# Two graph-attention layers with residual norms and an MLP, batched

A Trainium2 kernel in Tile, and a series of changes to it. Each change is traced through the code, then its result is given.

Two Python generators, `layer0` and `layer1`, emit the two layers for each batch entry, and a loop picks which one to step next by comparing progress and estimated readiness. Deferred work such as `values0`, `turn_sources`, `divide0`, `after0`, `heads_out` and `finish1` is entered in `chains` by `begin`; `advance` resumes a chain when its needs are ready on the estimated clocks, and `complete` forces it to its end. The kernel enters `tc.manual_schedule` for PE, Activation, DVE and Pool, so the order in which instructions are emitted is the order on those queues. Tiles come from `Ring` objects: before a slot is taken again, `settle` completes every chain, except one already in `running`, registered as a user of the tile that held it, and `bank0` hands out the two accumulator banks `acc0` and `acc1`. The constant tiles, `apart` among them, are outside the rings, so only emission order protects them.

## The inputs

The reference program's inputs, by name, type and shape:

~~~text
x: float32 [16, 1024, 256]
adj: int32 [16, 1024, 1024]
L0_gnn_W: float32 [4, 256, 64]
L0_gnn_a_src: float32 [4, 5, 64]
L0_gnn_a_dst: float32 [4, 5, 64]
L0_gnn_bias: float32 [4, 64]
L0_gnn_ln_gamma: float32 [4, 64]
L0_gnn_ln_beta: float32 [4, 64]
L1_gnn_gamma1: float32 [256]
L1_gnn_beta1: float32 [256]
L1_gnn_gamma2: float32 [256]
L1_gnn_beta2: float32 [256]
L1_gnn_W1: float32 [256, 1024]
L1_gnn_b1: float32 [1024]
L1_gnn_W2: float32 [1024, 256]
L1_gnn_b2: float32 [256]
~~~

## The kernel

This version passes the check below. Parts that the changes do not touch are left out, as marked.

~~~python
import math
from contextlib import ExitStack
import concourse.bass as bass
import concourse.tile as tile
from concourse import mybir
from concourse._compat import with_exitstack
from concourse.masks import make_identity
F32 = mybir.dt.float32
BF16 = mybir.dt.bfloat16
I32 = mybir.dt.int32
U8 = mybir.dt.uint8
AF = mybir.ActivationFunctionType
OP = mybir.AluOpType
PSUM = bass.MemoryType.PSUM
P = 128
NEG0 = -1e9
NEG1 = -1e30
EPS_HEAD = 1e-6
EPS = 1e-5
LOW = 1e-30
HIGH = 1e20
class Engine:
    def __init__(self, pace, name):
        self.pace, self.name = pace, name
    def __getattr__(self, op):
        method = getattr(getattr(self.pace.nc, self.name), op)
        def call(*args, **kwargs):
            self.pace.enter(self.name, op, args, kwargs)
            return method(*args, **kwargs)
        return call
class Ring:
    def __init__(self, pace, pool, bufs):
        self.pace, self.pool, self.bufs, self.taken = pace, pool, bufs, {}
    def tile(self, shape, dtype, name):
        taken = self.taken.setdefault(name, [])
        if len(taken) >= self.bufs:
            self.pace.settle(taken[-self.bufs])
        t = self.pool.tile(shape, dtype, name=name)
        self.pace.born(t.tensor.name)
        self.pace.read[t.tensor.name] = self.ready(name)
        taken.append(t.tensor.name)
        return t
    def ready(self, name, count=1):
        taken = self.taken.get(name, [])
        return max([self.pace.through(t) for t in taken[-self.bufs :][:count] if len(taken) >= self.bufs] + [0.0])
class Pace:
    LATENCY = {"tensor": 0.2, "scalar": 0.2, "vector": 0.12, "gpsimd": 0.2, "sync": 4.0}
    def __init__(self, nc):
        self.nc = nc
        self.free = dict.fromkeys(self.LATENCY, 0.0)
        self.written, self.read = {}, {}
        self.array = self.table = None
        self.born = self.settle = lambda tile: None
        for name in self.LATENCY:
            setattr(self, name, Engine(self, name))
    def __getattr__(self, name):
        return getattr(self.nc, name)
    def through(self, tile):
        return max(self.written.get(tile, 0.0), self.read.get(tile, 0.0))
    def now(self):
        return self.free["tensor"]
    def cost(self, engine, op, aps, kwargs):
        n = max(a.free_size() for a in aps)
        if engine == "tensor":
            double = aps[1].dtype == F32
            if op == "transpose":
                array, t = (P, P), 0.107 if double else 0.054
            else:
                array = aps[1].shape[0], aps[1].free_size()
                t = aps[0].free_size() * (4 if double else 1) / 2400 * (array[0] / P) * (max(array[1], 32) / P)
            if array != self.array:
                self.array, t = array, t + 0.1
            return t
        if engine == "scalar":
            t = 0.0
            func = next((a for a in kwargs.values() if a in (AF.Exp, AF.Gelu)), None)
            if func is not None and func != self.table:
                self.table, t = func, 1.28
            if "accum_out" in kwargs:
                t += 0.2
            if n <= 8:
                return t + 0.1
            return t + (0.13 + n / 1450 if aps[1].space == PSUM else 0.2 + n / 1050)
        if engine == "vector":
            return 0.17 if n <= 16 else 0.075 + n / 960
# ... lines 86 to 123 left out
):
    nc = Pace(tc.nc)
    B, N, D = x.shape
    H0, _, HO = w0.shape
    T = a_src.shape[2]
    DFF = w1.shape[1]
    H1 = 8
    HD = D // H1
    NB = N // P
    DC = D // P
    FC = DFF // P
    HALF = 512
    NH = N // HALF
    BPH = HALF // P
    Q = 32
    TILE = 64
    PAIR = 2
    GB = 2
    QUAD = 4
# ... lines 143 to 146 left out
    const = ctx.enter_context(tc.tile_pool(name="const", bufs=1))
    def ring(name, bufs, **kwargs):
        return Ring(nc, ctx.enter_context(tc.tile_pool(name=name, bufs=bufs, **kwargs)), bufs)
# ... lines 150 to 154 left out
    E = mybir.EngineType
    ctx.enter_context(tc.manual_schedule(engines={E.PE, E.Activation, E.DVE, E.Pool}))
    ident = const.tile([P, P], F32, name="ident")
    make_identity(nc.nc, ident)
    identb = const.tile([P, P], BF16, name="identb")
    nc.vector.tensor_copy(identb, ident)
    spread = const.tile([P, P], F32, name="spread")
# ... lines 162 to 164 left out
    unit = const.tile([P, Q], F32, name="unit")
    nc.vector.memset(unit, 0.0)
    nc.vector.memset(unit[:, 0:1], 1.0)
    mhalf = const.tile([P, BPH * H0], F32, name="mhalf")
    nc.vector.memset(mhalf, -0.5)
    NR = NB * (H1 + 2 * H0)
    okr = const.tile([P, NR], F32, name="okr")
    nc.vector.memset(okr, 1.0)
    shift_c = const.tile([P, 1], F32, name="shift_c")
    nc.vector.memset(shift_c, NEAR0)
    types = const.tile([P, B * NB], F32, name="types")
    w0e = const.tile([P, DC, D + 2 * H0], F32, name="w0e")
# ... lines 177 to 179 left out
    apart = [const.tile([P, H0, Q], F32, name=f"apart{g}") for g in range(GB)]
# ... lines 181 to 183 left out
    at = one.tile([P, 3, PAIR, HO, T], F32, name="v0")
    vectors = [at[:, i, :, :, :] for i in range(3)] + [one.tile([P, PAIR, HO, T], F32, name="xl")]
# ... lines 186 to 195 left out
    def rows(queue, src, name):
        t = const.tile([P, D], F32, name=name)
        queue.dma_start(t, bass.AP(tensor=src.tensor, offset=src.offset, ap=[[0, P], [1, D]]))
        return t
    bias0_r = rows(nc.scalar, bias0, "bias0_r")
    for i, (_, _, dst) in enumerate(terms):
        for c in range(DC):
            t = two.tile([P, H0, HO], F32, name="z")
# ... lines 204 to 211 left out
    lng0_r, lnb0_r, b2_r = [
        const.tile([P, D], F32, name=name) for name in ("lng0_r", "lnb0_r", "b2_r")
    ]
    g1_c, be1_c, g2_c, be2_c = [const.tile([P, DC], F32, name=name) for name in ("g1_c", "be1_c", "g2_c", "be2_c")]
    w1_sb = const.tile([P, DC, DFF], F32, name="w1_sb")
    w2_sb = const.tile([P, FC, D], F32, name="w2_sb")
    b1_sb = const.tile([P, FC], F32, name="b1_sb")
    def at_time(t):
        return lambda: t
    def later_weights():
        for t, src in ((lng0_r, lng0), (lnb0_r, lnb0), (b2_r, b2)):
# ... lines 223 to 225 left out
        nc.sync.dma_start(b1_sb, b1.rearrange("c p -> p c"))
        yield "tensor", at_time(nc.now() + 6.0)
        nc.sync.dma_start(w1_sb, w1.rearrange("(c p) f -> p c f", p=P))
        nc.sync.dma_start(w2_sb, w2.rearrange("(c p) d -> p c d", p=P))
        yield "tensor", at_time(nc.now() + 24.0)
        pb = ps_o.tile([P, FC], F32, name="po")
        for f in range(FC):
# ... lines 233 to 244 left out
    def power(src, n, name):
        r = small.tile([P, n], F32, name=name)
        nc.gpsimd.tensor_tensor(r, src, mhalf[:, :n], op=OP.pow)
        return r
    def statistics(src, mv):
        st = small.tile([P, 6], F32, name="st")
        nc.vector.bn_stats(st, src)
        nc.vector.bn_aggr(mv, st)
    def minus_mean(mean, r, n):
        t = small.tile([P, n], F32, name=f"t{n}")
        nc.vector.scalar_tensor_tensor(t, mean, -1.0, r, op0=OP.mult, op1=OP.mult)
        return t
    def scale_shift(dst, src, t, r, n):
        for g in range(n):
            nc.scalar.activation(dst[:, g, :], src[:, g, :], AF.Identity, bias=t[:, g : g + 1], scale=r[:, g : g + 1])
    banks0 = [{"busy": False, "readers": [], "taken": i} for i in range(2)]
    def bank0(shape, dtype=F32):
        i = min((i for i in range(2) if not banks0[i]["busy"]), key=lambda i: banks0[i]["taken"])
        for chain in banks0[i]["readers"]:
            complete(chain)
        banks0[i].update(readers=[], taken=1 + max(bank["taken"] for bank in banks0))
        return ps_a.tile(shape, dtype, f"acc{i}"), banks0[i]
    def bank0_ready():
        return min(ps_a.ready(f"acc{i}") for i in range(2) if not banks0[i]["busy"])
    def side_ready():
        return bank0_ready() if place[1][1] < ATTN1 else ps_s.ready("ps")
    def side_bank(shape):
        if place[1][1] < ATTN1:
            return bank0(shape)[0]
        return ps_s.tile(shape, F32, name="ps")
    def transpose_rows(dst, src, scale=None, shift=None):
# ... lines 276 to 280 left out
        if scale is None:
            nc.scalar.copy(dst, pt)
        else:
            for c in range(DC):
                nc.scalar.activation(
                    dst[:, c, :], pt[:, c, :], AF.Identity, bias=shift[:, c : c + 1], scale=scale[:, c : c + 1]
                )
    chains = []
    def when(needs):
        return max([n() if callable(n) else nc.written.get(n.tensor.name, 0.0) for n in needs] + [0.0])
    running, users = [], {}
    def uses(chain, tile):
        users.setdefault(tile, []).append(chain)
    def born(tile):
        if running:
            uses(running[-1], tile)
    def settle(tile):
        for chain in users.pop(tile, []):
            if chain not in running:
                complete(chain)
    nc.born, nc.settle = born, settle
    def begin(chain, engine, *needs):
        for n in needs:
            if not callable(n):
                uses(chain, n.tensor.name)
        chains.append([chain, engine, needs])
    def run(item):
        running.append(item[0])
        step = next(item[0], None)
        running.pop()
        if step is None:
            chains.remove(item)
        else:
            item[1:] = step[0], step[1:]
    def advance():
        for _ in range(2):
            for item in list(chains):
                if item in chains and when(item[2]) <= max(nc.now(), nc.free[item[1]]):
                    run(item)
    def waits(chain):
        return any(item[0] is chain for item in chains)
    def complete(chain):
        for item in list(chains):
            if item[0] is chain:
                while item in chains:
                    run(item)
    def load_x(t, b, k, count):
        nc.sync.dma_start(t, x[b, k * P : (k + count) * P, :].rearrange("(g p) d -> p g d", p=P))
    adj_blocks = {}
    x_blocks = {}
    def load_adj(i):
        b, k = divmod(i, NB)
        if b < B:
            ak = adj_blocks[i] = three.tile([P, N], BF16, name="ak")
            nc.gpsimd.dma_start(ak, adj[b, k * P : (k + 1) * P, :])
    def load_blocks(i):
        b, k = divmod(i, NB // GB)
        if b < B:
            xk = x_blocks[i] = two.tile([P, GB, D], F32, name="xk")
            load_x(xk, b, k * GB, GB)
    def prepare(b, hb, esr, v0, dinv, mask):
        def turn_mask(k):
            i = b * NB + k
            ak = adj_blocks.pop(i)
            pt, _ = bank0([P, NB, P], BF16)
            for j in range(NB):
                nc.tensor.transpose(pt[:, j, :], ak[:, j * P : (j + 1) * P], identb)
            nc.scalar.activation(
                mask[k // BPH][:, :, k % BPH * P : (k % BPH + 1) * P],
                pt,
                AF.Square,
                bias=shift_c,
                scale=-(NEAR0 + NEAR1),
                accum_out=types[:, i : i + 1],
            )
            load_adj(i + 3)
        turning, scaling = [], []
        for k in range(0, NB, GB):
            i = b * (NB // GB) + k // GB
            load_blocks(i + 1)
            xk = x_blocks.pop(i)
            xT = one.tile([P, DC, GB * P], F32, name="xT")
            transpose_rows(xT, xk)
            yield 0.45, bank0_ready
            turn_mask(k)
            yield 0.5, bank0_ready, xT
            if k % BPH == 0:
                finish_norms(b - 1, k // BPH)
                hb.append(one.tile([P, BPH, D], F32, name=f"hb{k // BPH}"))
            for g in range(GB):
                if g == 0:
                    for chain in turning:
                        complete(chain)
                ph, _ = bank0([P, D + 2 * H0])
                for c in range(DC):
                    nc.tensor.matmul(ph, xT[:, c, g * P : (g + 1) * P], w0e[:, c, :], start=c == 0, stop=c == DC - 1)
                nc.scalar.copy(apart[g][:, :, 0], ph[:, D + H0 : D + 2 * H0])
                nc.scalar.activation(v0[:, k + g, :, HO], ph[:, D : D + H0], AF.Exp)
                nc.scalar.activation(dinv[:, k + g, :], ph[:, D : D + H0], AF.Exp, scale=-0.99)
                scaling.append(values0(v0[:, k + g, :, :], ph))
                begin(scaling[-1], "vector", ph)
                nc.scalar.copy(hb[-1][:, (k + g) % BPH, :], ph[:, 0:D])
                yield 0.9, bank0_ready
                if g == 0:
                    turn_mask(k + 1)
                    yield 0.5, bank0_ready, xT
            turning.append(turn_sources(esr[:, k * P : (k + GB) * P]))
            begin(turning[-1], "tensor", bank0_ready, *apart)
        for chain in turning + scaling:
            complete(chain)
    def turn_sources(dst):
        es, _ = bank0([P, GB, P])
        for g in range(GB):
            nc.tensor.transpose(es[:, g, :], apart[g].rearrange("p h q -> p (h q)"), ident)
        nc.scalar.copy(dst, es.rearrange("p g q -> p (g q)"))
        yield from ()
    def values0(v, ph):
        t = two.tile([P, H0, HO], F32, name="z")
        nc.vector.tensor_add(t.rearrange("p h e -> p (h e)"), ph[:, 0:D], bias0_r)
        nc.vector.tensor_mul(v[:, :, 0:HO], t, v[:, :, HO : HO + 1].to_broadcast([P, H0, HO]))
        yield from ()
    def attention0(b, hb, v0, esr, dinv, factors, mask, rinv):
        groups = [(n, pair) for n in range(NH) for pair in range(H0 // PAIR)]
        steps = [(n, hd, j4) for n in range(NH) for hd in range(H0) for j4 in range(0, NB, 4)]
        def spread_factor(n, pair):
            cb = two.tile([P, PAIR, HALF], F32, name="cb")
            pbs = [ps_s.tile([P, HALF], F32, name="ps") for _ in range(PAIR)]
            for e in range(PAIR):
                q = slice((pair * PAIR + e) * Q, (pair * PAIR + e + 1) * Q)
                nc.tensor.matmul(pbs[e], spread[q, :], esr[q, n * HALF : (n + 1) * HALF], start=True, stop=True)
            for e in range(PAIR):
                nc.scalar.activation(cb[:, e, :], pbs[e], AF.Exp, scale=0.99)
            return cb
        def weights(n, hd, j4):
            ps = []
            cb = cbs[n, hd // PAIR]
            for j2 in (j4, j4 + 2):
                p = four.tile([P, 2, HALF], F32, name="p0")
# ... lines 419 to 429 left out
        def products(ps, hd, j4, av):
            for i in range(4):
                for q in range(BPH):
                    for at in range(0, P, TILE):
                        nc.tensor.matmul(
                            av[at : at + TILE, q, :],
                            ps[i // 2][:, i % 2, q * P + at : q * P + at + TILE],
                            v0[:, j4 + i, hd, :],
                            start=j4 + i == 0 and q == 0,
                            stop=j4 + i == NB - 1 and q == BPH - 1,
                        )
        cbs = {groups[0]: spread_factor(*groups[0])}
        yield 1.0,
        nc.vector.tensor_copy(factors, v0[:, :, :, HO])
        ps = weights(*steps[0])
        yield 1.0, bank0_ready, *ps
        for i, (n, hd, j4) in enumerate(steps):
            if j4 == 0:
                av, bank = bank0([P, BPH, HO + 1])
                bank["busy"] = True
            products(ps, hd, j4, av)
            if i + 1 < len(steps):
                ps = weights(*steps[i + 1])
            if j4 == 0 and i + 3 < len(steps) and hd % PAIR == PAIR - 1:
                g = steps[i + 3][0], steps[i + 3][1] // PAIR
                cbs[g] = spread_factor(*g)
            if j4 == NB - 4:
                t = two.tile([P, BPH, HO], F32, name="relu")
                relu = divide0(av, t, rinv[:, n * BPH : (n + 1) * BPH, hd])
                norms[b, n, hd] = after0(b, n, hd, t, relu, hb[n])
                bank["busy"] = False
                bank["readers"] = [relu]
                begin(relu, "vector", av)
                begin(norms[b, n, hd], "vector", lambda: nc.now() + 1.0 if waits(relu) else 0.0, t)
            yield (2.0, *ps, *([bank0_ready] if j4 == NB - 4 else []))
    def divide0(av, t, rinv):
        nc.vector.reciprocal(rinv, av[:, :, HO])
        yield "scalar", rinv
        for q in range(BPH):
            nc.scalar.activation(t[:, q, :], av[:, q, 0:HO], AF.Relu, scale=rinv[:, q : q + 1])
    def after0(b, n, hd, t, relu, o):
        complete(relu)
        h = o[:, :, hd * HO : (hd + 1) * HO]
        nc.vector.tensor_add(h, h, t)
        if hd % PAIR < PAIR - 1:
            return
        for first in range(hd):
            complete(norms[b, n, first])
        rowwise = [P, BPH, D]
        heads = slice((hd - PAIR + 1) * HO, (hd + 1) * HO)
        oh = o[:, :, heads].rearrange("p g (h e) -> p g h e", e=HO)
        per_head = [P, BPH, PAIR, HO]
        s = small.tile([P, BPH, PAIR], F32, name="s0")
# ... lines 483 to 487 left out
        sq = one.tile([P, BPH, PAIR * HO], F32, name="sq")
        nc.scalar.activation(sq, o[:, :, heads], AF.Square)
        if hd == H0 - 1:
            xl = one.tile(rowwise, F32, name="xl")
            load_x(xl, b, n * BPH, BPH)
        yield "vector", sq
        v = small.tile([P, BPH, PAIR], F32, name="v0s")
# ... lines 495 to 509 left out
        mv = small.tile([P, BPH, 2], F32, name="mv0")
        for g in range(BPH):
            statistics(o[:, g, :], mv[:, g, :])
        v2 = small.tile([P, 2, BPH], F32, name="v2")
# ... lines 514 to 518 left out
        ratio = small.tile([P, BPH], F32, name="ratio")
# ... lines 520 to 522 left out
        normed = one.tile(rowwise, F32, name="sq")
        scale_shift(normed, o, t, r2, BPH)
        yield "tensor", normed, side_ready
        nT = two.tile([P, DC, HALF], F32, name="nT")
# ... lines 527 to 529 left out
        x1 = three.tile(rowwise, F32, name="x1")
# ... lines 531 to 533 left out
        v1 = three.tile([P, BPH, H1, HD + 1], F32, name="v1")
# ... lines 535 to 545 left out
    def attention1(half, mask, rinv, done):
        steps = [(n, quad, jb) for n in range(NH) for quad in range(H1 // QUAD) for jb in range(NB)]
        def exponentials(n, quad, jb):
            keys = slice(jb % BPH * P, (jb % BPH + 1) * P)
            of_keys, of_queries = half(jb // BPH)[2], half(n)[2]
            tiles = [ps_s.tile([P, HALF], F32, name="ps") for _ in range(QUAD)]
# ... lines 552 to 555 left out
            for e in range(0, QUAD, PAIR):
                p = six.tile([P, PAIR, HALF], F32, name="p")
# ... lines 558 to 561 left out
        def masked(n, quad, jb, ps):
            for p in ps:
                nc.vector.tensor_mul(p, p, mask[n][:, jb, None, :].to_broadcast([P, PAIR, HALF]))
        def products(quad, jb, ps, moved, held):
            values = half(jb // BPH)[1][:, jb % BPH, :, :]
            for e in range(PAIR):
# ... lines 568 to 572 left out
            for e in range(PAIR):
                hd = quad * QUAD + PAIR + e
                for q in range(BPH):
                    for at in range(0, P, Q):
                        nc.tensor.matmul(
                            held[at : at + Q, q, e, :],
                            ps[1][:, e, q * P + at : q * P + at + Q],
                            values[:, hd, :],
# ... lines 581 to 583 left out
        LAG = 2
        ready = {}
        def logits_ready():
            return ps_s.ready("ps", QUAD)
        def outs_ready():
            return ps_o.ready("po", 2)
        for i in range(len(steps) + LAG):
            if i < len(steps):
                ready[i] = exponentials(*steps[i])
            if 0 <= i - 1 < len(steps):
                masked(*steps[i - 1], ready[i - 1])
            if i < LAG:
# ... lines 596 to 598 left out
            if jb == 0:
                moved = ps_o.tile([P, HALF], F32, name="po")
                held = ps_o.tile([P, BPH, PAIR, HD + 1], F32, name="po")
            products(quad, jb, ready.pop(i - LAG), moved, held)
            if jb == NB - 1:
                if quad == 0:
                    o = one.tile([P, BPH, D], F32, name="o0")
                chain = heads_out(n, quad, moved, held, o, rinv)
                begin(chain, "vector", held, moved, o)
                if quad == H1 // QUAD - 1:
                    done(n, o, chain)
            yield (2.5, logits_ready, *ready.get(i - LAG + 1, ()), *([outs_ready] if jb == NB - 1 else []))
    def heads_out(n, quad, moved, held, o, rinv):
        oT = two.tile([P, HALF], F32, name="oT1")
        nc.scalar.copy(oT, moved)
        of_heads = o.rearrange("p k (h e) -> p k h e", e=HD)
        rinv = rinv[:, n * BPH : (n + 1) * BPH, :]
        def divide(first, sums, src):
            heads = slice(quad * QUAD + first, quad * QUAD + first + PAIR)
            nc.vector.reciprocal(rinv[:, :, heads], sums)
            nc.vector.tensor_mul(
                of_heads[:, :, heads, :], src, rinv[:, :, heads][:, :, :, None].to_broadcast([P, BPH, PAIR, HD])
            )
        yield "vector", held
        divide(PAIR, held[:, :, :, HD], held[:, :, :, 0:HD])
        yield "tensor", oT, side_ready
        pt = side_bank([P, BPH, QUAD, Q])
        for q in range(BPH):
            nc.tensor.transpose(
                pt[:, q, :, :].rearrange("p e z -> p (e z)"), oT[:, q * P : (q + 1) * P], ident
            )
        yield "vector", pt
        divide(0, pt[:, :, PAIR:, 0], pt[:, :, 0:PAIR, :])
    def finish1(o, x1, yT, heads):
        complete(heads)
        rowwise = [P, BPH, D]
        nc.vector.tensor_add(o, o, x1)
        mv = small.tile([P, BPH, 2], F32, name="mv1")
        for g in range(BPH):
            statistics(o[:, g, :], mv[:, g, :])
        v = small.tile([P, BPH], F32, name="v1s")
        nc.vector.tensor_scalar(v, mv[:, :, 1], EPS, None, op0=OP.add)
        r = power(v, BPH, "r1")
        nc.vector.tensor_add(x1, x1, o)
        yield "vector", r
        t = minus_mean(mv[:, :, 0], r, BPH)
        yield "scalar", t
        scale_shift(o, o, t, r, BPH)
        for g in range(0, BPH, GB):
            yield "tensor", o, side_ready
            transpose_rows(yT[:, :, g * P : (g + GB) * P], o[:, g : g + GB, :])
    def add_bias2(x1):
        nc.vector.tensor_add(x1, x1, b2_r[:, None, :].to_broadcast([P, BPH, D]))
        yield from ()
    def in_range(values):
        for op, bound in ((OP.max, LOW), (OP.min, HIGH)):
            seen = small.tile([P, NR], F32, name="seen")
            nc.vector.scalar_tensor_tensor(seen, values, bound, values, op0=op, op1=OP.is_equal)
            nc.vector.tensor_tensor(okr, okr, seen, op=OP.min)
    def mlp(b, halves):
        chunks = [(n, q) for n in range(NH) for q in range(0, BPH, GB)]
        def first(yT, q, f, hid):
            ph = ps_s.tile([P, GB * P], F32, name="ps")
            for c in range(DC):
                nc.tensor.matmul(
                    ph,
                    w1_sb[:, c, f * P : (f + 1) * P],
                    yT[:, c, q * P : (q + GB) * P],
                    start=c == 0,
                    stop=c == DC - 1,
                )
            nc.scalar.activation(hid[f // 4][:, f % 4, :], ph, AF.Gelu, bias=b1_sb[:, f : f + 1], scale=1.0)
        def second(n, q, g, hid, x1):
            k = n * BPH + q + g
            complete(halves[n][3])
            po = ps_o.tile([P, D], F32, name="po")
            for f in range(FC):
                nc.tensor.matmul(
                    po,
                    hid[f // 4][:, f % 4, g * P : (g + 1) * P],
                    w2_sb[:, f, :],
                    start=f == 0,
                    stop=f == FC - 1,
                )
                if f == FC // 2 - 1:
                    yield 1.75,
            begin(last_norm(b, k, po, x1[:, q + g, :]), "vector", po)
        def units_ready():
            return ps_s.ready("ps", 2)
        def before_ready():
            return ps_o.ready("po")
        before = []
        for n, q in chunks:
            complete(halves[n][2])
            x1, yT = halves[n][:2]
            hid = []
            for f in range(FC):
                if f % 4 == 0:
                    hid.append(three.tile([P, 4, GB * P], F32, name="hid"))
                first(yT, q, f, hid)
                if f % 2 == 1:
                    yield (1.75, *((before_ready,) if f < 2 * GB and before else (units_ready, yT)))
                    if f < 2 * GB and before:
                        yield from second(*before.pop(0))
                        yield 1.75, units_ready
            before = [(n, q, g, hid, x1) for g in range(GB)]
        for part in before:
            yield from second(*part)
            yield 1.75, before_ready
    def last_norm(b, k, po, x1):
        z = four.tile([P, 1, D], F32, name="z")
        nc.vector.tensor_add(z[:, 0, :], po, x1)
        mv = small.tile([P, 2], F32, name="mv")
        statistics(z[:, 0, :], mv)
        v = small.tile([P, 1], F32, name="v")
# ... lines 714 to 722 left out
    def finish_norms(b, n):
        for chain in [c for at, c in norms.items() if at[:2] == (b, n)]:
            complete(chain)
    place = [[0, 0.0], [0, 0.0]]
    def layer0():
        for b in range(B):
            place[0][:] = b, 0.0
            seen = three.tile([P, NR], F32, name="ranges")
# ... lines 731 to 734 left out
            esr = one.tile([P, N], F32, name="esr")
            dinv = two.tile([P, NB, H0], F32, name="dinv")
            v0 = one.tile([P, NB, H0, HO + 1], F32, name="v0")
            mask = [two.tile([P, NB, HALF], U8, name=f"mask{n}") for n in range(NH)]
            yield from prepare(b, hb, esr, v0, dinv, mask)
            handed[b] = seen, rinv1, mask
            yield from attention0(b, hb, v0, esr, dinv, factors, mask, rinv0)
        place[0][:] = B, 0.0
    def layer1():
        for b in range(B):
            place[1][:] = b, 0.0
            seen, rinv1, mask = handed.pop(b)
            def half(n):
                finish_norms(b, n)
                return handed[b, n]
            yT = [two.tile([P, DC, HALF], F32, name="yT") for _ in range(NH)]
            halves = {}
            def done(n, o, heads):
                x1 = handed[b, n][0]
                chain = finish1(o, x1, yT[n], heads)
                bias = add_bias2(x1)
                halves[n] = x1, yT[n], chain, bias
                begin(chain, "vector", lambda: nc.now() + 1.0 if waits(heads) else 0.0, o)
                begin(bias, "vector", at_time(nc.now() + 24.0), x1)
            yield from attention1(half, mask, rinv1, done)
            complete(weights_of_later)
            yield from mlp(b, halves)
            in_range(seen)
# ... lines 763 to 765 left out
    SLACK = 0.12
    COURSE = [(0.0, 1.0), (ATTN1, 1.45), (WORK1 - 18.0, 2.0), (WORK1, 2.0)]
    def wanted():
        b, done = place[1]
        for (start, low), (end, high) in zip(COURSE, COURSE[1:]):
            if done < end:
                return b + low + (high - low) * (done - start) / (end - start)
        return b + COURSE[-1][1]
# ... lines 774 to 776 left out
    weights_of_later = later_weights()
    begin(weights_of_later, "tensor", at_time(3.0))
    streams, needs = [layer0(), layer1()], [(), ()]
    while any(streams):
        (b0, done0), target = place[0], wanted()
        at0 = b0 + done0 / WORK0
        which = 0 if streams[0] and (at0 < target or not streams[1]) else 1
        if all(streams):
            late = [when(n) - nc.now() for n in needs]
            other = 1 - which
            allowed = at0 < min(target + SLACK, place[1][0] + 2.05) if other == 0 else at0 > target - SLACK
            if allowed and late[which] > max(late[other], 0.0) + 0.3:
                which = other
# ... lines 790 to 798 left out
    right = const.tile([P, B * NB], F32, name="right")
    nc.vector.tensor_scalar(right, types, N / 2 + 2.0, None, op0=OP.is_lt)
    nc.vector.tensor_reduce(ok, right, axis=mybir.AxisListType.X, op=OP.min)
    least = const.tile([P, 1], F32, name="least_r")
# ... lines 803 to 825 left out
):
    nc = tc.nc
    B, N, D = x.shape
    H0, _, HO = w0.shape
    T = a_src.shape[2]
    DFF = w1.shape[1]
    H1 = 8
    HD = D // H1
    NB = N // P
    DC = D // P
    FC = DFF // P
    HALF = 512
    NH = N // HALF
    BPH = HALF // P
    R = H0 * T
    G = 32
    SCALE1 = 1.0 / math.sqrt(HD)
    assert H0 * HO == D and R <= G and DC * P == D and NB * P == N
    const = ctx.enter_context(tc.tile_pool(name="const", bufs=1))
    one = ctx.enter_context(tc.tile_pool(name="one", bufs=1))
    two = ctx.enter_context(tc.tile_pool(name="two", bufs=2))
    three = ctx.enter_context(tc.tile_pool(name="three", bufs=3))
    small = ctx.enter_context(tc.tile_pool(name="small", bufs=4))
    ps_s = ctx.enter_context(tc.tile_pool(name="ps_s", bufs=2, space=PSUM))
    ps_t = ctx.enter_context(tc.tile_pool(name="ps_t", bufs=2, space=PSUM))
    ps_o = ctx.enter_context(tc.tile_pool(name="ps_o", bufs=2, space=PSUM))
    ident = const.tile([P, P], F32, name="ident")
    make_identity(nc, ident)
    sel = const.tile([3 * G, R], BF16, name="sel")
# ... lines 855 to 857 left out
    mhalf = const.tile([P, H0], F32, name="mhalf")
    nc.vector.memset(mhalf, -0.5)
    w0_sb = const.tile([P, DC, H0, HO], F32, name="w0_sb")
# ... lines 861 to 864 left out
    for name, src in (("asrc", a_src), ("adst", a_dst)):
        a = const.tile([P, DC, 3 * G], F32, name=name)
# ... lines 867 to 873 left out
    def rows(src, name):
        t = const.tile([P, D], F32, name=name)
        nc.scalar.dma_start(t, bass.AP(tensor=src.tensor, offset=src.offset, ap=[[0, P], [1, D]]))
        return t
# ... lines 878 to 885 left out
    w1_sb = const.tile([P, DC, DFF], F32, name="w1_sb")
    nc.scalar.dma_start(w1_sb, w1.rearrange("(c p) f -> p c f", p=P))
    w2_sb = const.tile([P, FC, D], F32, name="w2_sb")
    nc.scalar.dma_start(w2_sb, w2.rearrange("(c p) d -> p c d", p=P))
    b1_sb = const.tile([P, FC], F32, name="b1_sb")
    nc.scalar.dma_start(b1_sb, b1.rearrange("c p -> p c"))
    def rstd(var, eps, n):
        v = small.tile([P, n], F32, name=f"v{n}")
        nc.vector.tensor_scalar(v, var, eps, None, op0=OP.add)
        r = small.tile([P, n], F32, name=f"r{n}")
        nc.gpsimd.tensor_tensor(r, v, mhalf[:, :n], op=OP.pow)
        return r
    def normalise(dst, src):
        st = small.tile([P, 6], F32, name="st")
        nc.vector.bn_stats(st, src)
        mv = small.tile([P, 2], F32, name="mv")
        nc.vector.bn_aggr(mv, st)
        r = rstd(mv[:, 1:2], EPS, 1)
        nc.vector.tensor_scalar(dst, src, mv[:, 0:1], r, op0=OP.subtract, op1=OP.mult)
    def norm_affine(dst, src, g, b):
        t = two.tile([P, D], F32, name="na")
        normalise(t, src)
        nc.gpsimd.tensor_mul(t, t, g)
        nc.gpsimd.tensor_add(dst, t, b)
    def transpose_rows(dst, src, k):
        pt = ps_t.tile([P, BPH, P], F32, name="pt")
        for c in range(DC):
            nc.tensor.transpose(pt[:, c, :], src[:, k, c * P : (c + 1) * P], ident)
        nc.scalar.copy(dst[:, :, k * P : (k + 1) * P], pt[:, :DC, :])
    def prepare(xb):
        xT = two.tile([P, DC, N], F32, name="fT")
        for k in range(NB):
            transpose_rows(xT, xb, k)
        h = one.tile([P, NB, D], F32, name="h")
        for k in range(NB):
            ph = ps_o.tile([P, D], F32, name="po")
# ... lines 922 to 924 left out
        hT = one.tile([P, DC, N], F32, name="big")
        for m in range(DC):
            ph = ps_s.tile([P, N], F32, name="ps")
# ... lines 928 to 935 left out
        for name, a in zip(("es3", "ed3"), avec):
            pe = ps_s.tile([P, N], F32, name="ps")
# ... lines 938 to 941 left out
            e3 = two.tile([3 * G, N], BF16, name=name)
            rest = one.tile([3 * G, N], F32, name="rest")
# ... lines 944 to 953 left out
    def masks(b, k, neg1):
        ak = two.tile([P, N], I32, name="ak")
        nc.sync.dma_start(ak, adj[b, k * P : (k + 1) * P, :])
        mt = two.tile([P, T, N], U8, name="mt")
        for t in range(T):
            nc.gpsimd.tensor_scalar(mt[:, t, :], ak, float(t + 1), None, op0=OP.is_equal)
        neg0 = two.tile([P, N], F32, name="neg0")
        nc.gpsimd.tensor_scalar(neg0, ak, 0.0, NEG0, op0=OP.is_equal, op1=OP.mult)
        nc.gpsimd.tensor_scalar(neg1[:, k, :], ak, 0.0, NEG1, op0=OP.is_le, op1=OP.mult)
        return mt, neg0
    def logits0(k, hd, es3, ed3, mt, neg0, sums):
        w = two.tile([P, N], F32, name="w")
        for t in range(T):
            yield
            r = hd * T + t
            e = ps_s.tile([P, N], F32, name="ps")
# ... lines 970 to 985 left out
        p = three.tile([P, N], F32, name="p")
        nc.vector.scalar_tensor_tensor(p, w, 0.01, w, op0=OP.mult, op1=OP.max)
        mx = small.tile([P, 1], F32, name="mx")
        nc.vector.tensor_tensor_reduce(p, p, neg0, 1.0, -3e38, OP.add, OP.max, mx)
        nmx = small.tile([P, 1], F32, name="nmx")
# ... lines 991 to 993 left out
    def after0(k, av, sums, xb, h, x1, nrm):
        rinv = small.tile([P, H0], F32, name="rinv0")
        nc.vector.reciprocal(rinv, sums)
        o = two.tile([P, H0, HO], F32, name="o")
# ... lines 998 to 1001 left out
        mv = small.tile([P, H0, 2], F32, name="mv0")
        for hd in range(H0):
            st = small.tile([P, 6], F32, name="st")
# ... lines 1005 to 1014 left out
    def logits1(k, hd, nT, neg1, sums, mxs):
        c, q = divmod(hd * HD, P)
        s = ps_s.tile([P, N], F32, name="ps")
# ... lines 1018 to 1022 left out
        p = three.tile([P, N], F32, name="p")
        mx = mxs[:, hd : hd + 1]
        nc.vector.tensor_tensor_reduce(p, s, neg1[:, k, :], SCALE1, -3e38, OP.add, OP.max, mx)
        nmx = small.tile([P, 1], F32, name="nmx")
# ... lines 1027 to 1029 left out
    def after1(k, av, sums, mxs, x1, xs, yT):
        edge = small.tile([P, H1], F32, name="edge")
        nc.vector.tensor_scalar(edge, mxs, NEG1 / 10, None, op0=OP.is_gt)
        rinv = small.tile([P, H1], F32, name="rinv1")
# ... lines 1034 to 1037 left out
        o = two.tile([P, H1, HD], F32, name="o")
# ... lines 1039 to 1043 left out
        y = two.tile([P, 1, D], F32, name="y")
        norm_affine(y[:, 0, :], of, g2_r, be2_r)
        pt = ps_t.tile([P, BPH, P], F32, name="pt")
# ... lines 1047 to 1049 left out
    def mlp(b, yT, xs):
        for n in range(NH):
            cols = slice(n * HALF, (n + 1) * HALF)
            hid = one.tile([P, FC, HALF], F32, name="big")
            for f in range(FC):
                ph = ps_s.tile([P, HALF], F32, name="ps")
                for c in range(DC):
                    nc.tensor.matmul(
                        ph, w1_sb[:, c, f * P : (f + 1) * P], yT[:, c, cols], start=c == 0, stop=c == DC - 1
                    )
                nc.scalar.activation(hid[:, f, :], ph, AF.Gelu, bias=b1_sb[:, f : f + 1], scale=1.0)
            for q in range(BPH):
                k = n * BPH + q
                po = ps_o.tile([P, D], F32, name="po")
                for f in range(FC):
                    nc.tensor.matmul(
                        po, hid[:, f, q * P : (q + 1) * P], w2_sb[:, f, :], start=f == 0, stop=f == FC - 1
                    )
                z = two.tile([P, D], F32, name="z")
                nc.vector.tensor_add(z, po, xs[:, k, :])
                normalise(z, z)
                nc.sync.dma_start(out[b, k * P : (k + 1) * P, :], z)
    def attention(nheads, width, front, values, after):
        todo = [(k, hd) for k in range(NB) for hd in range(nheads)]
        acc, weights, turned = {}, {}, {}
        def products(k, hd):
            if hd == 0:
                acc[k] = ps_o.tile([P, nheads, width], F32, name="po")
# ... lines 1078 to 1090 left out
        def turn(k, hd):
            p = weights.pop((k, hd))
            pT = turned[k, hd] = three.tile([P, NB, P], F32, name="pT")
            for g in range(NH):
                pt = ps_t.tile([P, BPH, P], F32, name="pt")
                for q in range(BPH):
                    j = g * BPH + q
                    nc.tensor.transpose(pt[:, q, :], p[:, j * P : (j + 1) * P], ident)
                nc.scalar.copy(pT[:, g * BPH : (g + 1) * BPH, :], pt)
                yield
        def logits(k, hd):
            weights[k, hd] = yield from front(k, hd)
# ... lines 1103 to 1107 left out
    with tc.For_i(0, B) as b:
        xb = two.tile([P, NB, D], F32, name="xb")
        nc.sync.dma_start(xb, x[b].rearrange("(k p) d -> p k d", p=P))
        h, es3, ed3 = prepare(xb)
        neg1 = one.tile([P, NB, N], BF16, name="neg1")
        x1 = one.tile([P, NB, D], F32, name="x1")
        nrm = one.tile([P, NB, D], F32, name="nrm")
        nT = two.tile([P, DC, N], F32, name="fT")
        sums, mxs, extra = {}, {}, {}
        def front0(k, hd):
            if hd == 0:
                extra[k] = masks(b, k, neg1)
                sums[k] = small.tile([P, H0], F32, name="sums0")
            return (yield from logits0(k, hd, es3, ed3, *extra[k], sums[k]))
        def done0(k, av):
            after0(k, av, sums.pop(k), xb, h, x1, nrm)
            transpose_rows(nT, nrm, k)
        attention(H0, HO, front0, h, done0)
        xs = one.tile([P, NB, D], F32, name="xs")
        yT = two.tile([P, DC, N], F32, name="fT")
        def front1(k, hd):
            if hd == 0:
                sums[k] = small.tile([P, H1], F32, name="sums1")
                mxs[k] = small.tile([P, H1], F32, name="mxs1")
            yield
            return logits1(k, hd, nT, neg1, sums[k], mxs[k])
        def done1(k, av):
            after1(k, av, sums.pop(k), mxs.pop(k), x1, xs, yT)
# ... lines 1136 to 1138 left out
def tile_two_graph_layers(ctx: ExitStack, tc: tile.TileContext, *args: bass.AP):
    nc = tc.nc
    pool = ctx.enter_context(tc.tile_pool(name="outcome", bufs=1))
    ok = pool.tile([P, 1], F32, name="ok")
    fast_path(tc, *args, ok)
    verdict = pool.tile([1, 1], I32, name="verdict")
    with tc.tile_pool(name="ps_v", bufs=1, space=PSUM) as ps_v, tc.tile_pool(name="sb_v", bufs=1) as sb_v:
        ident = sb_v.tile([P, P], F32, name="ident_v")
        make_identity(nc, ident)
        row = ps_v.tile([1, P], F32, name="row")
        nc.tensor.transpose(row, ok, ident)
        least = sb_v.tile([1, 1], F32, name="least")
# ... lines 1151 to 1157 left out
_INS = [
# ... lines 1159 to 1162 left out
def kernel(**inputs):
# ... lines 1164 to 1174 left out
    for name in _INS:
        a = _np.ascontiguousarray(laid[name])
        arrays[f"in_{name}_dram"] = a
        args.append(nc.dram_tensor(f"in_{name}_dram", a.shape, _mybir.dt.from_np(a.dtype), kind="ExternalInput").ap())
    shape = tuple(laid["x"].shape)
    args.append(nc.dram_tensor("out_0_dram", shape, F32, kind="ExternalOutput").ap())
# ... lines 1181 to 1185 left out
~~~

## The check

Each version is built for the chip and then run in the instruction-level simulator with its race detector on. The run must end, and the outputs must be finite and agree with the reference within bounds. A version can fail by a data race (a PSUM bank conflict among them), a semaphore race, a deadlock, NaN or inf, wrong values, a read of memory that it has not written, or a refusal by the build. The simulator fills memory that was never written with NaN and refuses most reads of bytes that still belong to an earlier tile. Tile gives a tile its slot at its first write; tiles of one tag take their slots in the order in which the code first writes them, while other ready work may be reordered; a deadlock over slots is found when the kernel is built.

## Change 1, to the kernel above

~~~diff
--- before.py
+++ after.py
@@ -31,7 +31,7 @@
 class Ring:
     def __init__(self, pace, pool, bufs):
         self.pace, self.pool, self.bufs, self.taken = pace, pool, bufs, {}
-    def tile(self, shape, dtype, name):
+    def tile(self, shape, dtype, name, passing=False):
         taken = self.taken.setdefault(name, [])
         if len(taken) >= self.bufs:
             self.pace.settle(taken[-self.bufs])
@@ -247,7 +247,7 @@
         nc.gpsimd.tensor_tensor(r, src, mhalf[:, :n], op=OP.pow)
         return r
     def statistics(src, mv):
-        st = small.tile([P, 6], F32, name="st")
+        st = small.tile([P, 6], F32, name="st", passing=True)
         nc.vector.bn_stats(st, src)
         nc.vector.bn_aggr(mv, st)
     def minus_mean(mean, r, n):
@@ -754,7 +754,7 @@
                 chain = finish1(o, x1, yT[n], heads)
                 bias = add_bias2(x1)
                 halves[n] = x1, yT[n], chain, bias
-                begin(chain, "vector", lambda: nc.now() + 1.0 if waits(heads) else 0.0, o)
+                begin(chain, "vector", lambda: math.inf if waits(heads) else 0.0, o)
                 begin(bias, "vector", at_time(nc.now() + 24.0), x1)
             yield from attention1(half, mask, rinv1, done)
             complete(weights_of_later)
~~~

The change adds a `passing` parameter to `Ring.tile`, sets it for `st`, and returns `math.inf` for `finish1` while `heads` waits. Two things are to be checked: whether `settle` on a reused `st` never leads `complete` into a generator already in `running`, and whether `finish1` is emitted before `mlp` reads `yT[n]` and before the slot of `o` is reused.

`Ring.tile` now accepts `passing`, but no line of its body reads it, so `settle` and `born` still act on `st` as before. `run` puts a generator in `running` before `next`, and `settle` resumes only under `if chain not in running`. A chain becomes a user of `st` inside `statistics`. `finish1` gets there after `complete(heads)`, and `after0` after `complete(relu)` and its loop over `norms`. A chain found through `st` is therefore suspended beyond these `complete` calls. The unguarded one still ahead, in `bank0`, completes `readers`, and those are `divide0` chains, which take no tile and so never stand in `running` below another chain. No executing generator is entered twice.

`heads` is a parameter of `done`, so each lambda keeps its own chain. While that chain waits, `math.inf` exceeds every clock and `advance` passes `finish1` by; afterwards the value is 0.0. `complete` never consults `when`. In `mlp`, `complete(halves[n][2])` stands before `x1, yT = halves[n][:2]`, so `yT[n]` is written before `first` reads it. `begin` registered `finish1` under `o`, so the `one.tile` call for a later `o0` settles it before that tile exists. Its first line, `complete(heads)`, emits the last quad's divisions; the first quad's chain is registered under its own `moved` and `held`, which the last quad's `ps_o.tile` calls settled. `add_bias2` must follow the first part of `finish1`; it is held until 24.0 past the clock of `done`, and the estimated clocks let `heads` and `finish1`, which stand before it in `chains`, go first.

Verdict: it passes the check.

Result: the version passed the check.

## Change 2, to the kernel above

~~~diff
--- before.py
+++ after.py
@@ -460,7 +460,7 @@
                 bank["busy"] = False
                 bank["readers"] = [relu]
                 begin(relu, "vector", av)
-                begin(norms[b, n, hd], "vector", lambda: nc.now() + 1.0 if waits(relu) else 0.0, t)
+                begin(norms[b, n, hd], "vector", lambda: math.inf if waits(relu) else 0.0, t)
             yield (2.0, *ps, *([bank0_ready] if j4 == NB - 4 else []))
     def divide0(av, t, rinv):
         nc.vector.reciprocal(rinv, av[:, :, HO])
~~~

The change returns `math.inf` instead of `nc.now() + 1.0` as the readiness of `after0` while `relu` waits. Two things are to be checked: whether every `after0` is emitted before the slot of its `t` is reused and before `finish_norms` lets `hb[n]` be replaced, and whether `complete(relu)` always meets a `divide0` that is not already in `running`.

`begin(norms[b, n, hd], "vector", ..., t)` registers `after0` under `t`. The lambda's `relu` is a variable of `attention0`, so it looks at the newest `divide0`; `math.inf` can therefore hold back older `after0` chains too, but only in `advance`. `complete` ignores `when`. The call `t = two.tile([P, BPH, HO], F32, name="relu")` first settles the tile whose slot it will reuse. That completes its `after0`, which begins with `complete(relu)` and then adds `t` to `h`, all before the new `t` is written. In `prepare`, `finish_norms(b - 1, k // BPH)` stands directly before the new `hb` tile and completes every head of that half. `half(n)` makes the same call before it returns `handed[b, n]`.

Inside `after0`, `relu` is an argument, bound to its own chain. `divide0` consists of one `reciprocal`, one yield and `BPH` = 4 activations. It takes no ring tile and no bank, so nothing can call `settle` or `complete` while it executes. Each `complete(relu)` thus meets a suspended generator, or one already gone from `chains`, where the loop finds no item.

Verdict: it passes the check.

Result: the version passed the check.

## Change 3, to the kernel above

~~~diff
--- before.py
+++ after.py
@@ -384,10 +384,9 @@
                 if g == 0:
                     turn_mask(k + 1)
                     yield 0.5, bank0_ready, xT
-            turning.append(turn_sources(esr[:, k * P : (k + GB) * P]))
-            begin(turning[-1], "tensor", bank0_ready, *apart)
-        for chain in turning + scaling:
-            complete(chain)
+            turning = turn_sources(esr[:, k * P : (k + GB) * P])
+            begin(turning, "tensor", bank0_ready, *apart)
+        complete(turning)
     def turn_sources(dst):
         es, _ = bank0([P, GB, P])
         for g in range(GB):
~~~

The change binds `turning` to the newest `turn_sources` generator instead of appending to a list, and ends `prepare` by completing that one chain alone. Two things are to be checked: whether `for chain in turning` has the earlier `turn_sources` emitted before `apart` is overwritten, and whether every `values0` in `scaling` has written `v0` before `products` in `attention0` reads it.

`turning` starts as `[]` and after the first pair is a generator. At the next pair's `g == 0`, `for chain in turning` calls `next` on that generator itself. The body of `turn_sources` takes a bank, transposes `apart[0]` and `apart[1]`, copies to `dst` and ends with `yield from ()`, so one `next` emits everything and the loop body never runs. If `advance` ran it earlier, it is exhausted and nothing repeats. Either way the transposes precede that pair's `nc.scalar.copy(apart[g][:, :, 0], ...)`. `run` later gets `None` for the leftover item and removes it. The last generator gets `complete(turning)`.

`begin(scaling[-1], "vector", ph)` registers `values0` under `ph`, so reusing that accumulator settles it. With neither bank busy, `bank0` picks the lower `taken` and alternates. After the last `ph` at least two calls precede the first `products`: `es` in `complete(turning)` and then `av`. One of them retakes the bank of `ph`; every earlier `ph` has at least two later calls as well. The `factors` copy reads only column `HO`, which `prepare` itself writes with `AF.Exp`. All of `v0` is written before the matmuls read it.

Verdict: it passes the check.

Result: the version passed the check.
